# A change to a kernel

A Trainium2 kernel in raw Bass. Each change is traced through the code before it is run; then its result is given, and at the end why.

## The inputs

From the reference program:

~~~python
kernel_name = 'mk_flamingo_gated_d2_seqx_r8_99fe43'
~~~

The reference program's inputs, by name, type and shape:

~~~text
x: float32 [4, 512, 128]
ctx_1024: float32 [4, 77, 128]
g_xattn: float32 [2]
g_ffn: float32 [2]
L0_xattn_Wq: float32 [128, 128]
L0_xattn_bq: float32 [128]
L0_xattn_Wkv: float32 [128, 256]
L0_xattn_bkv: float32 [256]
L0_xattn_Wp: float32 [128, 128]
L0_xattn_bp: float32 [128]
L0_ffn_router_W: float32 [128, 8]
L0_ffn_router_b: float32 [8]
L0_ffn_ln_g: float32 [8, 128]
L0_ffn_ln_b: float32 [8, 128]
L0_ffn_W1: float32 [8, 128, 512]
L0_ffn_b1: float32 [8, 512]
L0_ffn_W2: float32 [8, 512, 128]
L0_ffn_b2: float32 [8, 128]
L1_xattn_wq: float32 [128, 128]
L1_xattn_bq: float32 [128]
L1_xattn_wk: float32 [128, 128]
L1_xattn_bk: float32 [128]
L1_xattn_wv: float32 [128, 128]
L1_xattn_bv: float32 [128]
L1_xattn_wo: float32 [128, 128]
L1_xattn_bo: float32 [128]
L1_ffn_gate_w: float32 [8, 128]
L1_ffn_correction_bias: float32 [8]
L1_ffn_Wg: float32 [8, 128, 64]
L1_ffn_Wu: float32 [8, 128, 64]
L1_ffn_Wd: float32 [8, 64, 128]
L1_ffn_Wg_s: float32 [128, 64]
L1_ffn_Wu_s: float32 [128, 64]
L1_ffn_Wd_s: float32 [64, 128]
~~~

## The kernel

This version passes the check below. Parts that the changes do not touch are left out, as marked.

~~~python
import concourse.bass as bass
from concourse import mybir
from contextlib import ExitStack
F32 = mybir.dt.float32
F32R = mybir.dt.float32r
I32 = mybir.dt.int32
ALU = mybir.AluOpType
ACT = mybir.ActivationFunctionType
AX = mybir.AxisListType
HP = 64
P = 128
B = 4
T = 4
Q = T * P
L = 2
S = 77
HD = 8
G = 4
HG = 4
H = G * HG
GW = HG * HD
KG = HG * S
C = -(-KG // P)
E = 8
# ... lines 25 to 33 left out
R = N + P
# ... lines 35 to 37 left out
R_BK, R_BQ, R_BV, R_B1, R_LNG, R_LNB, R_GW = 0, 8, 16, 18, 50, 58, 66
ROWS = 74
CH = [(c * P) % S for c in range(C)]
def build(nc, I, out):
    ctx = ExitStack()
    with ctx:
        def sb(name, shape, dt=F32):
            return ctx.enter_context(nc.sbuf_tensor(name, shape, dt))
        def sem(name):
            return ctx.enter_context(nc.semaphore(name))
        X = sb("X", [P, B * T, P])
        xn = sb("xn", [P, B * T, P])
        ctx_sb = sb("ctx_sb", [S, B, P])
        rows = sb("rows", [ROWS, P])
        cols = sb("cols", [P, ROWS])
        wq0 = sb("wq0", [P, P])
        wkv0 = sb("wkv0", [P, 2 * P])
        wnat = sb("wnat", [P, 4, P])
        wT = sb("wT", [P, 4, P])
        wv = sb("wv", [P, L, P])
        wp = sb("wp", [P, L, P])
        wpx = sb("wpx", [P, L, P])
        wkS = sb("wkS", [P, L, G, P])
        wqS = sb("wqS", [P, L, G, P])
        gains = sb("gains", [P, 4])
        tg = sb("tg", [P, 4])
        bpb = sb("bpb", [P, L, P])
        bpx = sb("bpx", [P, L, P])
        bvb = sb("bvb", [P, L, P])
# ... lines 67 to 72 left out
        wu1 = sb("wu1", [P, PAIRS + 1, P])
        wd1 = sb("wd1", [P, PAIRS + 1, P])
# ... lines 75 to 81 stand in the diff
        kst = sb("kst", [P, L, G, B * S])
# ... lines 83 to 90 stand in the diff
        rden = sb("rden", [P, Q])
        oT = sb("oT", [P, Q])
# ... lines 93 to 96 left out
        rt = sb("rt", [P, 3 * T])
        xa = sb("xa", [P, T, P])
        xh = sb("xh", [P, 2, T, P])
# ... lines 100 to 107 stand in the diff
        t4 = sb("t4", [P, T])
        e2 = sb("e2", [P, T])
# ... lines 110 to 112 left out
        both = sb("both", [P, T, E])
        before = sb("before", [P, T + 1, E])
# ... lines 115 to 122 left out
        earlier = sb("earlier", [P, P])
# ... lines 124 to 127 left out
        tileI = sb("tileI", [P, NT], I32)
        tileno = sb("tileno", [P, NT])
# ... lines 130 to 136 stand in the diff
        past = sb("past", [P, NT, E])
        eT = sb("eT", [P, NT])
# ... lines 139 to 144 left out
        xgT = flatPr[:, 8 * P:10 * P].rearrange("p (i n) -> p i n", i=2)
        hid = flatPr[:, 10 * P:(10 + 2 * FC) * P].rearrange("p (i c n) -> p i c n", i=2, c=FC)
# ... lines 147 to 172 stand in the diff
        k4_ready, mx_ps, mx_done, mt_ps, mz_sb = (sem(n) for n in (
            "k4_ready", "mx_ps", "mx_done", "mt_ps", "mz_sb"))
        s_ps, p_sb, pv_done, ot_sb, proj_ps, res_done = (sem(n) for n in (
            "s_ps", "p_sb", "pv_done", "ot_sb", "proj_ps", "res_done"))
        b1_ps, b1_sb, w1_scaled, bias_sb = (sem(n) for n in ("b1_ps", "b1_sb", "w1_scaled", "bias_sb"))
        xa_ready, xa_ps, xa_sb, lg_ps, dif_sb, e2_sb, both_sb, place_ps, row_sb = (sem(n) for n in (
            "xa_ready", "xa_ps", "xa_sb", "lg_ps", "dif_sb", "e2_sb", "both_sb", "place_ps", "row_sb"))
        scattered = [sem(f"scattered{b}") for b in range(B)]
        idle_zero, tails_sp, tails_act = (sem(n) for n in ("idle_zero", "tails_sp", "tails_act"))
        count_ps, table_sb, get_sb = (sem(n) for n in ("count_ps", "table_sb", "get_sb"))
        xg_in = [sem(f"xg_in{i}") for i in range(4)]
        y_st = [sem(f"y_st{i}") for i in range(4)]
        t_ps, xg_sb, wc_sb, h_ps, a_sb, y_ps, yo_sb = (sem(n) for n in (
            "t_ps", "xg_sb", "wc_sb", "h_ps", "a_sb", "y_ps", "yo_sb"))
        gates_zero = sem("gates_zero")
        gathered = [sem(f"gathered{i}") for i in range(B)]
        combined = sem("combined")
        n3_ready, t3_ps, t3_sb, l3_ps, l3_sb, e3_sb, c3_sb, c3_ps, c3h_sb, c3l_sb = (sem(n) for n in (
            "n3_ready", "t3_ps", "t3_sb", "l3_ps", "l3_sb", "e3_sb", "c3_sb", "c3_ps", "c3h_sb", "c3l_sb"))
        g_ps, u_ps, c_ps, sg_sb, su_sb, h3_sb, y3_ps, x_out = (sem(n) for n in (
            "g_ps", "u_ps", "c_ps", "sg_sb", "su_sb", "h3_sb", "y3_ps", "x_out"))
        stored = sem("stored")
        LN = L * B
        block = ctx.enter_context(nc.Block())
        def tails(eng, experts, done):
            eng.wait_ge(table_sb, 1)
            for e in experts:
                row = eng.value_load(tailI[0:1, e:e + 1], min_val=0, max_val=E * R)
# ... lines 201 to 210 stand in the diff
                sp.dma_start(w12[:, e, W2_AT:W2_AT + FF].rearrange("p (c n) -> p c n", c=FC),
                             I["L0_ffn_W2"][e].rearrange("(c p) n -> p c n", p=P)).then_inc(w2_in, 16)
            sp.dma_start(w12[:, :, B2_AT:B2_AT + P],
                         I["L0_ffn_b2"].rearrange("(o e) n -> o e n", o=1).broadcast_to([P, E, P])).then_inc(b2_in, 16)
            sp.wait_ge(zeroed, 4)
            for w, name in ((wg1, "L1_ffn_Wg"), (wu1, "L1_ffn_Wu")):
                sp.dma_start(w[:, 0:PAIRS, :].rearrange("p a (e i) -> p (a e) i", e=2),
                             I[name].rearrange("e d i -> d e i")).then_inc(m1w_in, 16)
                sp.dma_start(w[:, PAIRS, 0:I1], I[name + "_s"]).then_inc(m1w_in, 16)
            for two in range(2):
                sp.dma_start(wd1[I1 * two:I1 * (two + 1), 0:PAIRS, :],
                             I["L1_ffn_Wd"].rearrange("(a e) i n -> e i a n", e=2)[two]).then_inc(m1w_in, 16)
            sp.dma_start(wd1[0:I1, PAIRS, :], I["L1_ffn_Wd_s"]).then_inc(m1w_in, 16)
            sp.wait_ge(consts, 1)
            sp.dma_start(xs_dram[E * R:E * R + P, :], zero[:, :]).then_inc(idle_zero, 16)
            tails(sp, range(0, E, 2), tails_sp)
            def load_tile(i, ring):
                row = sp.value_load(offsetI[0:1, bass.ds(i, 1)], min_val=0, max_val=E * R)
                sp.dma_start(xg[:, ring, :], xs_dram[bass.ds(row, P), :]).then_inc(xg_in[ring], 16)
            sp.wait_ge(table_sb, 1)
            for b in range(B):
                sp.wait_ge(scattered[b], 16 * 2 * T)
            sp.wait_ge(idle_zero, 16)
            sp.wait_ge(tails_sp, 16 * (E // 2))
            sp.wait_ge(tails_act, 16 * (E // 2))
            def store_tile(i, ring):
                sp.wait_ge(yo_sb, i + 1)
                sp.dma_start(y_dram[bass.ds(i * P, P), :], yo[:, ring, :]).then_inc(y_st[ring], 16)
# ... lines 239 to 258 left out
        def _(pool):
            n = [0]
            def link(ins):
                n[0] += 1
                ins.then_inc(pstep, 1)
                pool.wait_ge(pstep, n[0])
            pool.memset(rows[:, :], 0.0).then_inc(zeroed, 1)
            pool.wait_ge(zeroed, 1)
            pool.memset(rows[0:8, 3 * GW:P], -1.0).then_inc(zeroed, 1)
            link(pool.memset(ident[:, :], 0.0))
            link(pool.affine_select(out=ident[:, :], in_=ident[:, :], compare_op=ALU.not_equal, fill=1.0,
                                    base=0, pattern=[[-1, P]], channel_multiplier=1))
            link(pool.memset(wg1[:, PAIRS, I1:P], 0.0))
            link(pool.memset(wu1[:, PAIRS, I1:P], 0.0))
            pool.memset(wd1[I1:P, PAIRS, :], 0.0).then_inc(zeroed, 2)
            pool.wait_ge(zeroed, 4)
            link(pool.memset(maskK[:, :, :], 1.0))
            for r in range(3):
                m = maskK[GW * r:GW * (r + 1), :, :]
                link(pool.affine_select(out=m, in_=m, compare_op=ALU.is_ge, fill=0.0, base=0,
                                        pattern=[[0, G], [-HD, HG]], channel_multiplier=1))
                link(pool.affine_select(out=m, in_=m, compare_op=ALU.is_ge, fill=0.0, base=HD - 1,
                                        pattern=[[0, G], [HD, HG]], channel_multiplier=-1))
            m = maskK[3 * GW:P, :, :]
            link(pool.affine_select(out=m, in_=m, compare_op=ALU.is_equal, fill=0.0, base=0,
                                    pattern=[[-HG, G], [-1, HG]], channel_multiplier=1))
            link(pool.memset(maskV[:, :, :], 1.0))
            for c in range(C):
                m = maskV[:, c, :].rearrange("p (g h d) -> p g h d", g=G, h=HG)
                link(pool.affine_select(out=m, in_=m, compare_op=ALU.is_ge, fill=0.0, base=P * c,
# ... lines 289 to 297 stand in the diff
                                    pattern=[[1, P]], channel_multiplier=-1))
            link(pool.iota(regionI[:, :], pattern=[[R, E]], base=0, channel_multiplier=0))
            link(pool.tensor_copy(region[:, :], regionI[:, :]))
            link(pool.iota(tileI[:, :], pattern=[[1, NT]], base=0, channel_multiplier=0))
# ... lines 302 to 304 left out
            for r in (0, 32, 64, 96):
                m = pick[r:r + E, :, :].rearrange("p a (e i) -> p a e i", e=2)
# ... lines 307 to 317 stand in the diff
                    o = K4[:, s % 2, g, 0:KG].rearrange("p (h k) -> p h k", h=HG)
                    k = kst[:, l, g, S * b:S * (b + 1)]
# ... lines 320 to 332 stand in the diff
                        pool.wait_ge(row_sb, b + 1)
                    for k in range(2):
                        pool.indirect_dma_start(
                            out=xs_dram, in_=xh[:, b % 2, t, :], in_offset=None,
# ... lines 337 to 352 stand in the diff
            def gather(b):
                for t in range(T):
                    for k, dst in enumerate((y1, y2)):
                        pool.indirect_dma_start(
                            out=dst[:, T * b + t, :], in_=y_dram, out_offset=None,
                            in_offset=bass.IndirectOffsetOnAxis(ap=getI[:, k, T * b + t:T * b + t + 1], axis=0),
# ... lines 359 to 372 stand in the diff
            bkv = I["L0_xattn_bkv"].rearrange("(g h x) -> g h x", g=G, h=HG)
            for r in range(3):
# ... lines 375 to 383 stand in the diff
            eng.dma_start(rows[R_B1:R_B1 + E * FC, :], I["L0_ffn_b1"].rearrange("e (c p) -> (e c) p", p=P)).then_inc(rows_in, 16)
# ... lines 385 to 395 stand in the diff
            eng.dma_start(bpb[:, 1, :], I["L1_xattn_bo"].rearrange("(o n) -> o n", o=1).broadcast_to([P, P])).then_inc(small_in, 16)
# ... lines 397 to 422 stand in the diff
                    eng.wait_ge(s_ps, G * C * (s - 1))
                eng.activation(Z[3 * GW:3 * GW + H, s % 2, :, :],
                               ps[3 * GW:3 * GW + H, F, :].unsqueeze(1).broadcast_to([H, G, Q]),
                               ACT.Copy).then_inc(mz_sb, 1)
            def exps(s, c, g):
                i = G * C * s + G * c + g
                n = C * s + c
                eng.wait_ge(s_ps, i + 1)
                if n >= 2 and g == 0:
                    eng.wait_ge(pv_done, n - 1)
                eng.activation(Pr[:, n % 2, g, :], ps[:, S0 + i % 2, :], ACT.Exp, scale=SCALE).then_inc(p_sb, 1)
            def route_copy(b):
                eng.wait_ge(xa_ps, b + 1)
                eng.activation(xaT[:, :], ps[:, RB, :], ACT.Copy).then_inc(xa_sb, 1)
# ... lines 437 to 439 left out
            def scale_w1(s):
                eng.wait_ge(b1_ps, s + 1)
                for e in (2 * s, 2 * s + 1):
                    w = w12[:, e, W1_AT:W1_AT + FF]
                    eng.activation(w, w, ACT.Copy, scale=cols[:, R_LNG + e:R_LNG + e + 1]).then_inc(w1_scaled, 1)
            def mix_copy(b):
                eng.wait_ge(t3_ps, b + 1)
                eng.activation(x3T[:, b, :], ps[:, RB, :], ACT.Copy).then_inc(t3_sb, 1)
# ... lines 448 to 450 left out
            def mix_gates(b):
                eng.wait_ge(c3_ps, b + 1)
                at = b % 2 * HP
# ... lines 454 to 459 left out
            def attention(l):
                s0 = l * B
# ... lines 462 to 489 left out
                        mix_gates(p)
            attention(0)
# ... lines 492 to 497 stand in the diff
                    eng.wait_ge(y_ps, i - 1)
                for c in range(FC):
                    ins = eng.activation(hid[:, par, c, :], ps[:, HB + par, P * c:P * (c + 1)], ACT.Gelu,
                                         bias=wcur[:, ring, B1_AT + c:B1_AT + c + 1])
# ... lines 502 to 519 left out
        @block.tensor
        def _(pe):
# ... lines 522 to 548 stand in the diff
                    pe.wait_ge(mz_sb, s)
                for t in range(T):
                    ins = nc.tensor.transpose(ps[:, F, P * t:P * (t + 1)], xn[:, T * (s % B) + t, :], ident[:, :])
# ... lines 552 to 557 stand in the diff
                ins.then_inc(v_ps, 1)
            def front_q(s, g):
# ... lines 560 to 562 left out
                if g == 1 and 2 <= s < B:
                    pe.wait_ge(b1_sb, s - 1)
# ... lines 565 to 579 stand in the diff
                       K4[0:3 * GW, s % 2, g, 0:KG]).then_inc(mx_ps, 1)
            def front_m(s):
                pe.wait_ge(mx_done, T * G * (s + 1))
                for t in range(T):
                    ins = mm(ps[:, F, P * t:P * (t + 1)], mpad[:, t, :], ident[:, :])
                ins.then_inc(mt_ps, 1)
            def scores(s, c, g):
                i = G * C * s + G * c + g
                if c == 0 and g == 0:
# ... lines 589 to 595 stand in the diff
                if c == 0:
                    pe.wait_ge(v_sb, s + 1)
                    if s:
                        pe.wait_ge(res_done, s)
                for bank, w in ((O, V4[:, s % 2, c, :]), (D, maskV[:, c, :])):
# ... lines 601 to 605 left out
            def w1_bias(s):
                pe.wait_ge(mx_done, T * G * min(s + 2, B))
                pe.wait_ge(w1_in, 16 * E)
# ... lines 609 to 676 left out
            def attention(l):
                s0 = l * B
# ... lines 679 to 735 left out
            route_logits(B - 1)
# ... lines 737 to 742 stand in the diff
                    pe.wait_ge(xg_sb, i - 1)
                nc.tensor.transpose(ps[:, TX + par, 0:P], xg[:, ring, :], ident[:, :]).then_inc(t_ps, 1)
# ... lines 745 to 753 left out
            def tile_out(i, par, ring):
# ... lines 755 to 757 left out
                for c in range(FC):
# ... lines 759 to 765 stand in the diff
            for u in range(1, 5):
# ... lines 767 to 785 left out
            pe.wait_ge(m1w_in, M1W)
            pe.wait_ge(p_sb, G * C * LN)
            pe.wait_ge(res_done, LN)
# ... lines 789 to 802 left out
        def _(dve):
            n = [0]
            def link(ins):
                n[0] += 1
                ins.then_inc(dstep, 1)
                dve.wait_ge(dstep, n[0])
            def rsqrt(m):
                v, y, t = ve[:, 0:m], rs[:, 0:m], rt[:, 0:m]
# ... lines 811 to 820 stand in the diff
                link(ins)
# ... lines 822 to 824 left out
                link(dve.tensor_scalar(ve[:, 0:m], mv[:, 0:m, 1], EPS, None, ALU.add))
            def scaled(m, dst, src, at=0):
                for t in range(m):
                    ins = dve.tensor_scalar(dst(t), src(t), mv[:, t, 0:1], rs[:, at + t:at + t + 1], ALU.subtract, ALU.mult)
                return ins
            def norm(m, dst, src):
                moments(m, src)
                rsqrt(m)
# ... lines 833 to 898 stand in the diff
                if s >= 2:
# ... lines 900 to 914 stand in the diff
                    dve.wait_ge(mx_ps, T * G * s + j + 1)
                    at = 3 * GW + HG * g
                    dve.tensor_reduce(mpad[:, t, at:at + HG], ps[:, F + j % 3, 0:KG].rearrange("p (h k) -> p h k", h=HG),
                                      AX.X, ALU.max).then_inc(mx_done, 1)
            def normalise(s):
                dve.wait_ge(pv_done, C * (s + 1))
# ... lines 921 to 923 left out
                dve.tensor_tensor(oT[:, :], ps[:, O, :], rden[:, :], ALU.mult).then_inc(ot_sb, 1)
            def residual(s):
# ... lines 926 to 928 left out
                dve.wait_ge(bias_sb, s + 1)
                ins = dve.tensor_tensor(xb, xb, ps[:, D, :].rearrange("p (t n) -> p t n", t=T), ALU.add)
                ins.then_inc(res_done, 1)
            def b1_copy(s):
                dve.wait_ge(b1_ps, s + 1)
                j = R_B1 + 2 * FC * s
                dve.tensor_tensor(w12[:, 2 * s:2 * s + 2, B1_AT:B1_AT + FC],
                                  ps[:, F + 2, 0:2 * FC].rearrange("p (e c) -> p e c", e=2),
                                  cols[:, j:j + 2 * FC].rearrange("p (e c) -> p e c", e=2), ALU.add).then_inc(b1_sb, 1)
            def route_norms(b):
                dve.wait_ge(res_done, b + 1)
                if b >= 2:
                    dve.wait_ge(scattered[b - 2], 16 * 2 * T)
# ... lines 942 to 991 left out
            def mix_choice(b):
# ... lines 993 to 1008 left out
                at = b % 2 * HP
                dve.tensor_tensor(gpad[:, :, at:at + E], ex[:, :, :], t4[:, :].unsqueeze(2).broadcast_to([P, T, E]),
                                  ALU.mult).then_inc(c3_sb, 1)
            def mix_gates(b):
                dve.wait_ge(c3h_sb, b + 1)
                at = b % 2 * HP
# ... lines 1015 to 1017 left out
            def mix_pair(i):
# ... lines 1019 to 1024 left out
                dve.tensor_tensor(h, sg[:, i % 2, :], ps[:, U3 + i % 2, :], ALU.mult).then_inc(su_sb, 1)
                dve.wait_ge(su_sb, i + 1)
                if a < PAIRS:
                    dve.wait_ge(c_ps, b * PAIRS + a + 1)
                    dve.tensor_tensor(h, h, ps[:, C3, :], ALU.mult).then_inc(h3_sb, 1)
                else:
                    dve.tensor_copy(rt[:, 0:1], rs[:, 0:1]).then_inc(h3_sb, 1)
            def mix_residual(b):
                dve.wait_ge(y3_ps, b + 1)
                xb = X[:, T * b:T * (b + 1), :]
                dve.scalar_tensor_tensor(out=xb, in0=ps[:, Y3 + b % 2, :].rearrange("p (t n) -> p t n", t=T),
                                         scalar=tg[:, 3:4], in1=xb, op0=ALU.mult, op1=ALU.add).then_inc(x_out, 1)
            def combine(b):
                dve.wait_ge(gathered[b], 16 * 2 * T)
                for y, w in ((y1, w_first), (y2, w_second)):
                    for t in range(T):
                        x = X[:, T * b + t, :]
                        ins = dve.scalar_tensor_tensor(out=x, in0=y[:, T * b + t, :], scalar=w[:, b, t:t + 1], in1=x,
                                                       op0=ALU.mult, op1=ALU.add)
                    if y is y1:
                        link(ins)
                ins.then_inc(combined, 1)
                dve.wait_ge(combined, b + 1)
                norm(T, lambda t: xn[:, T * b + t, :], lambda t: X[:, T * b + t, :]).then_inc(xn_ready, 1)
# ... lines 1049 to 1064 stand in the diff
                        b1_copy(s)
                    residual(s)
                    (route_norms if l == 0 else mix_norm)(s - s0)
                for s in range(s0, s0 + B):
                    more, prev = s + 1 < s0 + B, s > s0
                    p = s - s0 - 1
                    if prev:
# ... lines 1072 to 1079 stand in the diff
                        for t in range(T):
                            maxima(s + 1, t)
                    if prev:
                        (route_choice if l == 0 else mix_choice)(p)
                    if l == 1 and s + 2 < s0 + B:
# ... lines 1085 to 1091 left out
            dve.wait_ge(count_ps, 1)
            link(dve.tensor_copy(count[:, :], ps[:, RB, 0:E]))
# ... lines 1094 to 1101 stand in the diff
                                   tileno[:, :].unsqueeze(2).broadcast_to(k), ALU.is_le))
            link(dve.tensor_reduce(eT[:, :], past[:, :, :], AX.X, ALU.add))
            link(dve.tensor_tensor(past[:, :, :], past[:, :, :], tiles[:, :].unsqueeze(1).broadcast_to(k), ALU.mult))
            link(dve.tensor_reduce(sT[:, :], past[:, :, :], AX.X, ALU.add))
            link(dve.tensor_tensor(sT[:, :], tileno[:, :], sT[:, :], ALU.subtract))
# ... lines 1107 to 1121 left out
            def tile_out(i, par, ring, turn):
# ... lines 1123 to 1125 left out
                dve.tensor_tensor(yo[:, ring, :], ps[:, YB + par, 0:P], wcur[:, ring, B2_AT:B2_AT + P],
                                  ALU.add).then_inc(yo_sb, 1)
            dve.wait_ge(w1_scaled, E)
            dve.wait_ge(b1_sb, B)
            dve.wait_ge(w2_in, 16 * E)
# ... lines 1131 to 1136 stand in the diff
                                          op0=ALU.mult, op1=ALU.subtract))
            k = [P, B * T, E]
            flat = lambda a: a[:, :, :, :].rearrange("p b t e -> p (b t) e")
            link(dve.tensor_tensor(flat(place), flat(place), begin[:, :].unsqueeze(1).broadcast_to(k), ALU.add))
# ... lines 1141 to 1192 left out
~~~

## The check

Each version is built for the chip and then run in the instruction-level simulator with its race detector on. The run must end, and the outputs must be finite and agree with the reference within bounds. A version can fail by a data race, a semaphore race, a deadlock, NaN or inf, wrong values, a read of memory that it has not written, or a refusal by the build. The simulator fills memory that was never written with NaN and refuses most reads of bytes that still belong to an earlier tile. The race detector takes semaphore waits and drains, with what follows from them, as order. Queue order serves between TensorE's matmuls and transposes, except in the row-tile case below; on another engine it does not order a compute instruction's write after an earlier compute instruction's read, whatever the distance. It also counts as data races, when nothing orders them, two engines on one PSUM bank and 32-partition quadrant, reads included; two matmuls from different row tiles of one tiling mode into one bank and quadrant; and two Pool instructions in which different Q7 cores both read or both write the same 16 partitions, the cores being counted from each operand's start partition. A wait on an engine's compute instruction covers its earlier compute instructions. Most reads of SBUF or PSUM bytes last written under another tensor's name are refused, padding included.

## Change 1, to the kernel above

~~~diff
--- before.py
+++ after.py
@@ -75,7 +75,7 @@
         ident = sb("ident", [P, P])
         maskK = sb("maskK", [P, G, HG])
         maskV = sb("maskV", [P, C, P])
-        tri = sb("tri", [P, E, E])
+        tri = {m: sb(f"tri{m}", [P, T, m, m]) for m in (E, E // 2)}
         pick = sb("pick", [P, PAIRS, P])
         pickr = sb("pickr", [P, PAIRS, P], F32R)
         ctxT = sb("ctxT", [P, B, 3, S])
@@ -83,8 +83,8 @@
         K4 = sb("K4", [P, 2, G, C * P], F32R)
         V4 = sb("V4", [P, 2, C, P])
         Z = sb("Z", [P, 2, G, Q], F32R)
-        qhi = sb("qhi", [P, G, Q], F32R)
-        khi = qhi[:, :, 0:B * S]
+        khi = Z[:, 1, :, 0:B * S]
+        qf = sb("qf", [P, G, Q])
         xT = sb("xT", [P, Q])
         mpad = sb("mpad", [P, T, P])
         Pr = sb("Pr", [P, 2, G, Q])
@@ -100,8 +100,8 @@
         xaT = sb("xaT", [P, Q])
         lg = sb("lg", [P, T, E])
         lw = sb("lw", [P, T, E])
-        cmpa = sb("cmpa", [P, T, E, E])
-        cmpb = sb("cmpb", [P, T, E, E])
+        cmpa = sb("cmpa", [P, T * E * E])
+        cmpb = sb("cmpb", [P, T * E * E])
         rank = sb("rank", [P, T, E])
         gsc = sb("gsc", [P, T, E // 2])
         l1 = sb("l1", [P, T])
@@ -130,7 +130,7 @@
         count = sb("count", [P, E])
         tilesI = sb("tilesI", [P, E], I32)
         tiles = sb("tiles", [P, E])
-        tri8 = sb("tri8", [P, E, E])
+        sumtri = sb("sumtri", [P, E, E])
         begin = sb("begin", [P, E])
         end = sb("end", [P, E])
         tailI = sb("tailI", [P, E], I32)
@@ -147,26 +147,30 @@
         flatW = wcur[:, :, :].rearrange("p i w -> p (i w)")
         y1 = flatW[:, 0:N].rearrange("p (t n) -> p t n", n=P)
         y2 = flatW[:, N:2 * N].rearrange("p (t n) -> p t n", n=P)
-        gpad = sb("gpad", [P, T, P])
         cwT = sb("cwT", [P, B // 2, Q], F32R)
         w2flat = w12[:, :, :].rearrange("p e w -> p (e w)")
         part = lambda i, m, mem: mem[:, i * Q:(i + m) * Q].rearrange("p (a q) -> p a q", q=Q)
         x3T = part(0, B, w2flat)
         hT = part(B, 2 * (PAIRS + 1), w2flat)
+        gpad = w2flat[:, 14 * Q:15 * Q].rearrange("p (t n) -> p t n", t=T)
         sg = part(0, 2, flatPr)
         ps = ctx.enter_context(nc.psum_tensor("ps", [P, 8, 512], F32))
         S0, O, D, F, RB = 0, 2, 3, 4, 7
+        KB = (O, D, F + 2, RB)
+        K1 = 3 * GW + H
         QB = (F, F + 2, F + 1, F)
         G3, U3, C3, Y3 = 0, F, F + 2, O
         TX, HB, YB = 0, 2, 4
         xs_dram = nc.dram_tensor("expert_rows", [(E + 1) * R, P], F32).ap()
         y_dram = nc.dram_tensor("expert_out", [NT * P, P], F32).ap()
         x_in = [sem(f"x_in{b}") for b in range(B)]
-        ctx_in, rows_in, attw_in, small_in, w1_in, w2_in, b2_in, m1w_in = (sem(n) for n in (
-            "ctx_in", "rows_in", "attw_in", "small_in", "w1_in", "w2_in", "b2_in", "m1w_in"))
+        ctx_in, rows_in, attw_in, attw1_in, small_in, w1_in, w2_in, b2_in, m1w_in = (sem(n) for n in (
+            "ctx_in", "rows_in", "attw_in", "attw1_in", "small_in", "w1_in", "w2_in", "b2_in", "m1w_in"))
         zeroed = sem("zeroed")
         consts = sem("consts")
-        setup_ps, setup_sb, setup_act = sem("setup_ps"), sem("setup_sb"), sem("setup_act")
+        cols_ps, ctx_ps, wt_ps, prep_sb, tg_sb, k_ps, kh_sb, k_sb, bv_ps, bpx_sb, wv_sb = (sem(n) for n in (
+            "cols_ps", "ctx_ps", "wt_ps", "prep_sb", "tg_sb", "k_ps", "kh_sb", "k_sb", "bv_ps", "bpx_sb", "wv_sb"))
+        xh_sb = sem("xh_sb")
         dstep, astep, pstep = sem("dstep"), sem("astep"), sem("pstep")
         xn_ready, xt_ps, xt_sb, v_ps, v_sb, q_ps, qh_sb, z_sb = (sem(n) for n in (
             "xn_ready", "xt_ps", "xt_sb", "v_ps", "v_sb", "q_ps", "qh_sb", "z_sb"))
@@ -201,10 +205,16 @@
                 eng.dma_start(xs_dram[bass.ds(row, P), :], zero[:, :]).then_inc(done, 16)
         @block.sync
         def _(sp):
-            for b in range(B):
+            def load_x(b):
                 sp.dma_start(X[:, T * b:T * (b + 1), :],
                              I["x"][b].rearrange("(t p) d -> p t d", p=P)).then_inc(x_in[b], 16)
+            load_x(0)
             sp.dma_start(ctx_sb[:, :, :], I["ctx_1024"].rearrange("b k d -> k b d")).then_inc(ctx_in, 16)
+            sp.dma_start(wkv0[:, :], I["L0_xattn_Wkv"]).then_inc(attw_in, 16)
+            sp.dma_start(wq0[:, :], I["L0_xattn_Wq"]).then_inc(attw_in, 16)
+            sp.dma_start(wp[:, 0, :], I["L0_xattn_Wp"]).then_inc(attw_in, 16)
+            for b in range(1, B):
+                load_x(b)
             for e in range(E):
                 sp.dma_start(w12[:, e, W1_AT:W1_AT + FF], I["L0_ffn_W1"][e]).then_inc(w1_in, 16)
             for e in range(E):
@@ -289,9 +299,10 @@
                                         pattern=[[0, G], [-S, HG], [0, HD]], channel_multiplier=1))
                 link(pool.affine_select(out=m, in_=m, compare_op=ALU.is_ge, fill=0.0, base=S - 1 - P * c,
                                         pattern=[[0, G], [S, HG], [0, HD]], channel_multiplier=-1))
-            link(pool.memset(tri[:, :, :], 1.0))
-            link(pool.affine_select(out=tri[:, :, :], in_=tri[:, :, :], compare_op=ALU.is_gt, fill=0.0, base=0,
-                                    pattern=[[1, E], [-1, E]], channel_multiplier=0))
+            for m in (E, E // 2):
+                link(pool.memset(tri[m][:, :, :, :], 1.0))
+                link(pool.affine_select(out=tri[m][:, :, :, :], in_=tri[m][:, :, :, :], compare_op=ALU.is_gt, fill=0.0,
+                                        base=0, pattern=[[0, T], [1, m], [-1, m]], channel_multiplier=0))
             link(pool.memset(ones[:, :], 1.0))
             link(pool.memset(zero[:, :], 0.0))
             link(pool.affine_select(out=earlier[:, :], in_=ones[:, :], compare_op=ALU.is_gt, fill=0.0, base=0,
@@ -307,11 +318,10 @@
                 link(pool.affine_select(out=m, in_=m, compare_op=ALU.not_equal, fill=1.0, base=0,
                                         pattern=[[-2, PAIRS], [-1, 2], [0, I1]], channel_multiplier=1))
             link(pool.memset(mpad[:, :, :], 0.0))
-            link(pool.memset(gpad[:, :, :], 0.0))
             pool.tensor_copy(pickr[:, :, :], pick[:, :, :]).then_inc(consts, 1)
             def keys(s):
                 l, b = divmod(s, B)
-                pool.wait_ge(setup_sb, 3 + l)
+                pool.wait_ge(k_sb, G * (l + 1))
                 if s >= 2:
                     pool.wait_ge(s_ps, G * C * (s - 1))
                 for g in range(G):
@@ -320,13 +330,19 @@
                     pool.tensor_tensor(o, k.unsqueeze(1).broadcast_to([P, HG, S]),
                                        maskK[:, g, :].unsqueeze(2).broadcast_to([P, HG, S]),
                                        ALU.mult).then_inc(k4_ready, 1)
+                pool.wait_ge(k4_ready, G * (s + 1))
             def add_bias(s):
                 l, b = divmod(s, B)
-                if l == 0:
-                    pool.wait_ge(setup_sb, 5)
+                pool.wait_ge(bpx_sb, l + 1)
                 pool.wait_ge(xn_ready, s + 1)
                 xb = X[:, T * b:T * (b + 1), :]
                 pool.tensor_tensor(xb, xb, bpx[:, l, :].unsqueeze(1).broadcast_to([P, T, P]), ALU.add).then_inc(bias_sb, 1)
+                pool.wait_ge(bias_sb, s + 1)
+            def q_lower(s, g):
+                pool.wait_ge(qh_sb, G * s + g + 1)
+                z = Z[GW:2 * GW, s % 2, g, :]
+                pool.tensor_tensor(z, qf[GW:2 * GW, g, :], z.bitcast(F32), ALU.subtract).then_inc(z_sb, 1)
+                pool.wait_ge(z_sb, G * s + g + 1)
             def scatter(b):
                 for t in range(T):
                     if t == 0:
@@ -337,16 +353,22 @@
                             out_offset=bass.IndirectOffsetOnAxis(ap=rowI[:, k, b, t:t + 1], axis=0),
                         ).then_inc(scattered[b], 16)
             keys(0)
+            for g in range(G):
+                q_lower(0, g)
             keys(1)
             add_bias(0)
             add_bias(1)
-            keys(2)
-            for s in range(1, B):
+            for s in range(B):
                 if s + 1 < B:
+                    for g in range(G):
+                        q_lower(s + 1, g)
+                    keys(s + 2)
+                if 1 <= s and s + 1 < B:
                     add_bias(s + 1)
-                keys(s + 2)
-                scatter(s - 1)
+                if s >= 1:
+                    scatter(s - 1)
             scatter(B - 1)
+            keys(B + 1)
             pool.wait_ge(get_sb, 1)
             for u in range(4):
                 pool.wait_ge(y_st[u], 16 * len(range(u, NT, 4)))
@@ -359,14 +381,20 @@
                         ).then_inc(gathered[b], 16)
             gather(0)
             pool.memset(cwT[:, :, :].bitcast(F32), 0.0).then_inc(gates_zero, 1)
+            pool.wait_ge(gates_zero, 1)
+            for g in range(G):
+                q_lower(B, g)
             gather(1)
             add_bias(B)
             add_bias(B + 1)
-            gather(2)
-            gather(3)
-            for s in range(B + 1, 2 * B - 1):
-                keys(s + 1)
-                add_bias(s + 1)
+            for s in range(B, 2 * B - 1):
+                for g in range(G):
+                    q_lower(s + 1, g)
+                if s > B:
+                    add_bias(s + 1)
+                if s + 2 < 2 * B:
+                    keys(s + 2)
+                    gather(s + 2 - B)
         @block.scalar
         def _(eng):
             eng.wait_ge(zeroed, 2)
@@ -375,9 +403,9 @@
                 dst = slice(GW * r, GW * (r + 1))
                 eng.dma_start(rows[R_BK:R_BK + G, dst].rearrange("g (h d) -> g h d", h=HG),
                               bkv[:, :, 0:HD]).then_inc(rows_in, 16)
-                eng.dma_start(rows[R_BK + G:R_BK + 2 * G, dst], I["L1_xattn_bk"].rearrange("(g x) -> g x", g=G)).then_inc(rows_in, 16)
-                eng.dma_start(rows[R_BQ:R_BQ + G, dst], I["L0_xattn_bq"].rearrange("(g x) -> g x", g=G)).then_inc(rows_in, 16)
-                eng.dma_start(rows[R_BQ + G:R_BQ + 2 * G, dst], I["L1_xattn_bq"].rearrange("(g x) -> g x", g=G)).then_inc(rows_in, 16)
+            for at, n in ((R_BK + G, "L1_xattn_bk"), (R_BQ, "L0_xattn_bq"), (R_BQ + G, "L1_xattn_bq")):
+                eng.dma_start(rows[at:at + G, 0:3 * GW].rearrange("g (r x) -> g r x", r=3),
+                              I[n].rearrange("(g o x) -> g o x", g=G, o=1).broadcast_to([G, 3, GW])).then_inc(rows_in, 16)
             eng.dma_start(rows[R_BV:R_BV + 1, :].rearrange("o (h d) -> o h d", h=H),
                           I["L0_xattn_bkv"].rearrange("(o h x) -> o h x", o=1, h=H)[:, :, HD:2 * HD]).then_inc(rows_in, 16)
             eng.dma_start(rows[R_BV + 1:R_BV + 2, :], I["L1_xattn_bv"].rearrange("(o n) -> o n", o=1)).then_inc(rows_in, 16)
@@ -385,11 +413,6 @@
             eng.dma_start(rows[R_LNG:R_LNG + E, :], I["L0_ffn_ln_g"]).then_inc(rows_in, 16)
             eng.dma_start(rows[R_LNB:R_LNB + E, :], I["L0_ffn_ln_b"]).then_inc(rows_in, 16)
             eng.dma_start(rows[R_GW:R_GW + E, :], I["L1_ffn_gate_w"]).then_inc(rows_in, 16)
-            eng.dma_start(wq0[:, :], I["L0_xattn_Wq"]).then_inc(attw_in, 16)
-            eng.dma_start(wkv0[:, :], I["L0_xattn_Wkv"]).then_inc(attw_in, 16)
-            eng.dma_start(wp[:, 0, :], I["L0_xattn_Wp"]).then_inc(attw_in, 16)
-            for i, n in enumerate(("wq", "wk", "wv", "wo")):
-                eng.dma_start(wnat[:, i, :], I["L1_xattn_" + n]).then_inc(attw_in, 16)
             for i, (n, j) in enumerate((("g_xattn", 0), ("g_ffn", 2))):
                 eng.dma_start(gains[:, j:j + 2], I[n].rearrange("(o n) -> o n", o=1).broadcast_to([P, 2])).then_inc(small_in, 16)
             eng.dma_start(bpb[:, 0, :], I["L0_xattn_bp"].rearrange("(o n) -> o n", o=1).broadcast_to([P, P])).then_inc(small_in, 16)
@@ -397,26 +420,33 @@
             eng.dma_start(rb[:, :], I["L0_ffn_router_b"].rearrange("(o n) -> o n", o=1).broadcast_to([P, E])).then_inc(small_in, 16)
             eng.dma_start(cb[:, :], I["L1_ffn_correction_bias"].rearrange("(o n) -> o n", o=1).broadcast_to([P, E])).then_inc(small_in, 16)
             eng.dma_start(rw[:, :], I["L0_ffn_router_W"]).then_inc(small_in, 16)
+            for i, n in enumerate(("wq", "wk", "wv", "wo")):
+                eng.dma_start(wnat[:, i, :], I["L1_xattn_" + n]).then_inc(attw1_in, 16)
             eng.wait_ge(small_in, 16 * 7)
-            eng.activation(tg[:, :], gains[:, :], ACT.Tanh).then_inc(setup_act, 1)
-            for l in range(L):
-                eng.wait_ge(setup_ps, 4 + l)
+            eng.activation(tg[:, :], gains[:, :], ACT.Tanh).then_inc(tg_sb, 1)
+            def key_rows(l):
                 for g in range(G):
-                    ins = eng.activation(khi[2 * GW:3 * GW, g, :], ps[2 * GW:3 * GW, F + g, 0:B * S], ACT.Identity,
-                                         bias=cols[2 * GW:3 * GW, R_BK + G * l + g:R_BK + G * l + g + 1])
-                ins.then_inc(setup_act, 1)
-                if l == 0:
-                    eng.wait_ge(setup_sb, 3)
+                    eng.wait_ge(k_ps, G * l + g + 1)
+                    bias = cols[:, R_BK + G * l + g:R_BK + G * l + g + 1]
+                    eng.activation(kst[:, l, g, :], ps[:, KB[g], 0:B * S], ACT.Identity, bias=bias)
+                    third = slice(2 * GW, 3 * GW)
+                    eng.activation(khi[third, g, :], ps[third, KB[g], 0:B * S], ACT.Identity,
+                                   bias=bias[third]).then_inc(kh_sb, 1)
+            key_rows(0)
             def x_copy(s):
                 eng.wait_ge(xt_ps, s + 1)
                 eng.activation(xT[:, :], ps[:, F, :], ACT.Copy).then_inc(xt_sb, 1)
             def q_upper(s, g):
                 l = s // B
                 eng.wait_ge(q_ps, G * s + g + 1)
+                if s >= 2:
+                    eng.wait_ge(s_ps, G * C * (s - 1))
                 if s >= 1:
                     eng.wait_ge(z_sb, G * (s - 1) + g + 1)
-                eng.activation(qhi[GW:2 * GW, g, :], ps[GW:2 * GW, QB[g], :], ACT.Identity,
-                               bias=cols[GW:2 * GW, R_BQ + G * l + g:R_BQ + G * l + g + 1]).then_inc(qh_sb, 1)
+                bias = cols[:, R_BQ + G * l + g:R_BQ + G * l + g + 1]
+                eng.activation(Z[0:3 * GW, s % 2, g, :], ps[0:3 * GW, QB[g], :], ACT.Identity, bias=bias[0:3 * GW])
+                eng.activation(qf[GW:2 * GW, g, :], ps[GW:2 * GW, QB[g], :], ACT.Identity,
+                               bias=bias[GW:2 * GW]).then_inc(qh_sb, 1)
             def m_rows(s):
                 eng.wait_ge(mt_ps, s + 1)
                 if s >= 2:
@@ -492,6 +522,7 @@
             route_copy(B - 1)
             route_exp(B - 1)
             tails(eng, range(1, E, 2), tails_act)
+            key_rows(1)
             def gelu(i, par, ring):
                 eng.wait_ge(h_ps, i + 1)
                 if not isinstance(i, int) or i >= 2:
@@ -522,27 +553,20 @@
             def mm(o, w, x, start=True, stop=True):
                 return nc.tensor.matmul(o, w, x, start=start, stop=stop)
             pe.wait_ge(pstep, 2)
-            pe.wait_ge(rows_in, 16 * 18)
-            nc.tensor.transpose(ps[:, F, 0:ROWS], rows[:, :], ident[0:ROWS, 0:ROWS]).then_inc(setup_ps, 1)
+            pe.wait_ge(rows_in, 16 * 12)
+            nc.tensor.transpose(ps[:, F, 0:ROWS], rows[:, :], ident[0:ROWS, 0:ROWS]).then_inc(cols_ps, 1)
             pe.wait_ge(ctx_in, 16)
             for b in range(B):
                 ins = nc.tensor.transpose(ps[:, F + 1, S * b:S * (b + 1)], ctx_sb[:, b, :], ident[0:S, 0:S])
-            ins.then_inc(setup_ps, 1)
-            pe.wait_ge(attw_in, 16 * 7)
-            for i in range(4):
-                ins = nc.tensor.transpose(ps[:, F + 2, P * i:P * (i + 1)], wnat[:, i, :], ident[:, :])
-            ins.then_inc(setup_ps, 1)
-            for l in range(L):
-                pe.wait_ge(setup_sb, 2 + l)
+            ins.then_inc(ctx_ps, 1)
+            def key_products(l):
+                pe.wait_ge(prep_sb, l + 1)
                 for g in range(G):
-                    ins = mm(ps[:, F + g, 0:B * S], wkS[:, l, g, :],
-                             ctxT[:, :, 0, :])
-                ins.then_inc(setup_ps, 1)
-            pe.wait_ge(setup_sb, 4)
-            for l in range(L):
-                ins = mm(ps[:, F, P * l:P * (l + 1)], bvb[:, l, :], wp[:, l, :])
-            ins.then_inc(setup_ps, 1)
-            pe.wait_ge(setup_sb, 5)
+                    mm(ps[:, KB[g], 0:B * S], wkS[:, l, g, :], ctxT[:, :, 0, :]).then_inc(k_ps, 1)
+                mm(ps[:, S0, 0:P], bvb[:, l, :], wp[:, l, :]).then_inc(bv_ps, 1)
+                pe.wait_ge(kh_sb, G * (l + 1))
+                pe.wait_ge(bpx_sb, l + 1)
+            key_products(0)
             def front_x(s):
                 pe.wait_ge(xn_ready, s + 1)
                 if s % B:
@@ -552,6 +576,7 @@
                 ins.then_inc(xt_ps, 1)
             def front_v(s):
                 l, b = divmod(s, B)
+                pe.wait_ge(wv_sb, l + 1)
                 rep = ctxT[:, b, :, :].rearrange("p r k -> p (r k)")
                 for c in range(C):
                     ins = mm(ps[:, F + 1, P * c:P * (c + 1)], rep[:, CH[c]:CH[c] + P], wv[:, l, :])
@@ -565,15 +590,17 @@
                 if g == 2:
                     pe.wait_ge(v_sb, s + 1)
                 if g == 3:
-                    pe.wait_ge(z_sb, G * s + 1)
+                    pe.wait_ge(qh_sb, G * s + 1)
                 mm(ps[:, QB[g], :], wqS[:, l, g, :], xT[:, :]).then_inc(q_ps, 1)
             def front_mx(s, t):
                 for g in range(G):
                     j = G * t + g
                     if t == 0:
                         pe.wait_ge(k4_ready, G * s + g + 1)
+                    if t == 0:
+                        pe.wait_ge(z_sb, G * s + g + 1)
                     if j < 3:
-                        pe.wait_ge(z_sb, G * (s + 1))
+                        pe.wait_ge(qh_sb, G * (s + 1))
                     else:
                         pe.wait_ge(mx_done, T * G * s + j - 2)
                     mm(ps[:, F + j % 3, 0:KG], Z[0:3 * GW, s % 2, g, P * t:P * (t + 1)],
@@ -589,7 +616,8 @@
                     pe.wait_ge(mz_sb, s + 1)
                 if i >= 2:
                     pe.wait_ge(p_sb, i - 1)
-                mm(ps[:, S0 + i % 2, :], K4[:, s % 2, g, P * c:P * (c + 1)], Z[:, s % 2, g, :]).then_inc(s_ps, 1)
+                mm(ps[:, S0 + i % 2, :], K4[0:K1, s % 2, g, P * c:P * (c + 1)],
+                   Z[0:K1, s % 2, g, :]).then_inc(s_ps, 1)
             def pv(s, c):
                 n = C * s + c
                 pe.wait_ge(p_sb, G * (n + 1))
@@ -737,6 +765,12 @@
             route_places(B - 1)
             pe.wait_ge(row_sb, B)
             mm(ps[:, RB, 0:E], ones[:, :], before[:, T, :]).then_inc(count_ps, 1)
+            pe.wait_ge(attw1_in, 16 * 4)
+            pe.wait_ge(res_done, B)
+            for i in range(4):
+                ins = nc.tensor.transpose(ps[:, F + 1, P * i:P * (i + 1)], wnat[:, i, :], ident[:, :])
+            ins.then_inc(wt_ps, 1)
+            key_products(1)
             def tile_x(i, par, ring, turn):
                 pe.wait_ge(xg_in[ring], (turn + 1) * 16)
                 if not isinstance(i, int) or i >= 2:
@@ -759,7 +793,6 @@
                     ins = mm(ps[:, YB + par, 0:P], hid[:, par, c, :],
                              wcur[:, ring, W2_AT + P * c:W2_AT + P * (c + 1)], c == 0, c == FC - 1)
                 ins.then_inc(y_ps, 1)
-            pe.wait_ge(res_done, B)
             tile_x(0, 0, 0, 0)
             tile_x(1, 1, 1, 0)
             tile_hidden(0, 0, 0)
@@ -811,10 +844,9 @@
                 link(dve.tensor_scalar(y.bitcast(I32), v.bitcast(I32), -0.5, float(RSQRT_GUESS),
                                        ALU.mult, ALU.add))
                 for _ in range(3):
-                    link(dve.tensor_tensor(t, y, y, ALU.mult))
+                    link(dve.scalar_tensor_tensor(out=t, in0=y, scalar=-0.5, in1=y, op0=ALU.mult, op1=ALU.mult))
                     link(dve.tensor_tensor(t, t, v, ALU.mult))
-                    link(dve.tensor_scalar(t, t, -0.5, 1.5, ALU.mult, ALU.add))
-                    link(dve.tensor_tensor(y, y, t, ALU.mult))
+                    link(dve.scalar_tensor_tensor(out=y, in0=t, scalar=1.5, in1=y, op0=ALU.add, op1=ALU.mult))
             def moments(m, src):
                 for t in range(m):
                     ins = dve.bn_stats(st6w[:, t, :], src(t))
@@ -833,66 +865,48 @@
                 return scaled(m, dst, src)
             def ranks(x, m, into):
                 k = [P, T, m, m]
-                a, c = cmpa[:, :, 0:m, 0:m], cmpb[:, :, 0:m, 0:m]
-                xi = x.unsqueeze(3).broadcast_to(k)
-                xj = x.unsqueeze(2).broadcast_to(k)
-                dve.tensor_tensor(a, xj, xi, ALU.is_gt)
-                link(dve.tensor_tensor(c, xj, xi, ALU.is_equal))
-                link(dve.tensor_tensor(c, c, tri[:, 0:m, 0:m].unsqueeze(1).broadcast_to(k), ALU.mult))
-                link(dve.tensor_tensor(a, a, c, ALU.add))
-                link(dve.tensor_reduce(into, a, AX.X, ALU.add))
+                a, c = cmpa[:, 0:T * m * m], cmpb[:, 0:T * m * m]
+                shaped = a.rearrange("p (t i j) -> p t i j", t=T, i=m)
+                link(dve.tensor_tensor(shaped, x.unsqueeze(2).broadcast_to(k), x.unsqueeze(3).broadcast_to(k), ALU.subtract))
+                link(dve.scalar_tensor_tensor(out=c, in0=a, scalar=0.0, in1=tri[m][:, :, :, :].rearrange("p t i j -> p (t i j)"),
+                                              op0=ALU.is_ge, op1=ALU.mult))
+                link(dve.scalar_tensor_tensor(out=a, in0=a, scalar=0.0, in1=c, op0=ALU.is_gt, op1=ALU.max))
+                link(dve.tensor_reduce(into, shaped, AX.X, ALU.add))
             dve.memset(wkS[:, :, :, 3 * GW:P], 0.0)
             dve.memset(wqS[:, :, :, 3 * GW:P], 0.0)
-            dve.memset(Z[:, :, :, :].bitcast(F32), 0.0)
-            dve.memset(qhi[:, :, :].bitcast(F32), 0.0)
-            dve.memset(K4[:, :, :, :].bitcast(F32), 0.0)
-            dve.wait_ge(zeroed, 1)
-            dve.memset(rt[:, :], 0.0).then_inc(setup_sb, 1)
-            def norm_slot(s):
-                b = s % B
+            link(dve.memset(K4[:, :, :, KG:C * P].bitcast(F32), 0.0))
+            dve.wait_ge(x_in[0], 16)
+            norm(T, lambda t: xn[:, t, :], lambda t: X[:, t, :]).then_inc(xn_ready, 1)
+            for b in range(1, B):
                 dve.wait_ge(x_in[b], 16)
-                norm(T, lambda t: xn[:, T * b + t, :], lambda t: X[:, T * b + t, :]).then_inc(xn_ready, 1)
-            norm_slot(0)
-            dve.wait_ge(setup_ps, 1)
+            norm(3 * T, lambda t: xn[:, T + t, :], lambda t: X[:, T + t, :]).then_inc(xn_ready, 3)
+            dve.wait_ge(cols_ps, 1)
             link(dve.tensor_copy(cols[:, :], ps[:, F, 0:ROWS]))
-            dve.wait_ge(setup_ps, 2)
+            dve.wait_ge(ctx_ps, 1)
             dve.tensor_copy(ctxT[:, :, :, :], ps[:, F + 1, 0:B * S].rearrange("p (b k) -> p b k", b=B)
                             .unsqueeze(2).broadcast_to([P, B, 3, S]))
-            dve.wait_ge(setup_ps, 3)
-            link(dve.tensor_copy(wT[:, :, :], ps[:, F + 2, :].rearrange("p (i n) -> p i n", i=4)))
+            dve.wait_ge(attw_in, 16 * 3)
             kv0 = wkv0[:, :].rearrange("p (g h x) -> p g h x", g=G, h=HG)
-            for g in range(G):
-                rep = [P, 3, HG, HD]
-                for dst, src in ((wkS[:, 0], kv0[:, g, :, 0:HD]),
-                                 (wqS[:, 0], wq0[:, GW * g:GW * (g + 1)].rearrange("p (h d) -> p h d", h=HG)),
-                                 (wkS[:, 1], wT[:, 1, GW * g:GW * (g + 1)].rearrange("p (h d) -> p h d", h=HG)),
-                                 (wqS[:, 1], wT[:, 0, GW * g:GW * (g + 1)].rearrange("p (h d) -> p h d", h=HG))):
-                    dve.tensor_copy(dst[:, g, 0:3 * GW].rearrange("p (r h d) -> p r h d", r=3, h=HG),
-                                    src.unsqueeze(1).broadcast_to(rep))
-            dve.tensor_copy(wv[:, 0, :].rearrange("p (g h d) -> p g h d", g=G, h=HG), kv0[:, :, :, HD:2 * HD])
-            dve.tensor_copy(wv[:, 1, :], wT[:, 2, :])
-            dve.tensor_copy(wp[:, 1, :], wT[:, 3, :])
-            for l in range(L):
-                ins = dve.tensor_copy(bvb[:, l, :], cols[:, R_BV + l:R_BV + l + 1].broadcast_to([P, P]))
-            ins.then_inc(setup_sb, 1)
-            for l in range(L):
-                dve.wait_ge(setup_ps, 4 + l)
-                dve.wait_ge(setup_act, 2 + l)
+            def stack(l, wk, wq):
+                for dst, src in ((wkS, wk), (wqS, wq)):
+                    for g in range(G):
+                        dve.tensor_copy(dst[:, l, g, 0:3 * GW].rearrange("p (r h d) -> p r h d", r=3, h=HG),
+                                        src(g).unsqueeze(1).broadcast_to([P, 3, HG, HD]))
+                return dve.tensor_copy(bvb[:, l, :], cols[:, R_BV + l:R_BV + l + 1].broadcast_to([P, P]))
+            def lower_keys(l):
                 for g in range(G):
-                    ins = dve.scalar_tensor_tensor(out=kst[:, l, g, :], in0=ps[:, F + g, 0:B * S],
-                                                   scalar=cols[:, R_BK + G * l + g:R_BK + G * l + g + 1],
-                                                   in1=khi[:, g, :].bitcast(F32), op0=ALU.add, op1=ALU.subtract)
-                ins.then_inc(setup_sb, 1)
-            dve.wait_ge(setup_ps, 6)
-            dve.wait_ge(setup_act, 1)
-            for l in range(L):
+                    dve.wait_ge(kh_sb, G * l + g + 1)
+                    k = kst[2 * GW:3 * GW, l, g, :]
+                    dve.tensor_tensor(k, k, khi[2 * GW:3 * GW, g, :].bitcast(F32), ALU.subtract).then_inc(k_sb, 1)
+                dve.wait_ge(tg_sb, 1)
                 dve.tensor_scalar(wpx[:, l, :], wp[:, l, :], tg[:, l:l + 1], None, ALU.mult)
-            link(dve.tensor_tensor(bpb[:, :, :], ps[:, F, 0:L * P].rearrange("p (l n) -> p l n", l=L), bpb[:, :, :], ALU.add))
-            for l in range(L):
-                ins = dve.tensor_scalar(bpx[:, l, :], bpb[:, l, :], tg[:, l:l + 1], None, ALU.mult)
-            ins.then_inc(setup_sb, 1)
-            dve.wait_ge(setup_sb, 5)
-            link(dve.memset(qhi[2 * GW:3 * GW, :, :].bitcast(F32), 0.0))
+                dve.wait_ge(bv_ps, l + 1)
+                link(dve.tensor_tensor(bpb[:, l, :], ps[:, S0, 0:P], bpb[:, l, :], ALU.add))
+                dve.tensor_scalar(bpx[:, l, :], bpb[:, l, :], tg[:, l:l + 1], None, ALU.mult).then_inc(bpx_sb, 1)
+            stack(0, lambda g: kv0[:, g, :, 0:HD],
+                  lambda g: wq0[:, GW * g:GW * (g + 1)].rearrange("p (h d) -> p h d", h=HG)).then_inc(prep_sb, 1)
+            dve.tensor_copy(wv[:, 0, :].rearrange("p (g h d) -> p g h d", g=G, h=HG), kv0[:, :, :, HD:2 * HD]).then_inc(wv_sb, 1)
+            lower_keys(0)
             dve.wait_ge(consts, 1)
             def v_mask(s):
                 dve.wait_ge(v_ps, s + 1)
@@ -900,15 +914,6 @@
                     dve.wait_ge(pv_done, C * (s - 1))
                 dve.tensor_tensor(V4[:, s % 2, :, :], ps[:, F + 1, 0:C * P].rearrange("p (c n) -> p c n", c=C),
                                   maskV[:, :, :], ALU.mult).then_inc(v_sb, 1)
-            def z_rows(s, g):
-                l = s // B
-                dve.wait_ge(qh_sb, G * s + g + 1)
-                if s >= 2:
-                    dve.wait_ge(s_ps, G * C * (s - 1))
-                dve.scalar_tensor_tensor(out=Z[0:3 * GW, s % 2, g, :], in0=ps[0:3 * GW, QB[g], :],
-                                         scalar=cols[0:3 * GW, R_BQ + G * l + g:R_BQ + G * l + g + 1],
-                                         in1=qhi[0:3 * GW, g, :].bitcast(F32),
-                                         op0=ALU.add, op1=ALU.subtract).then_inc(z_sb, 1)
             def maxima(s, t):
                 for g in range(G):
                     j = G * t + g
@@ -1049,16 +1054,10 @@
             def attention(l):
                 s0 = l * B
                 v_mask(s0)
-                for g in range(G):
-                    z_rows(s0, g)
-                if l == 0:
-                    for b in range(1, B):
-                        dve.wait_ge(x_in[b], 16)
-                    norm(3 * T, lambda t: xn[:, T + t, :], lambda t: X[:, T + t, :]).then_inc(xn_ready, 3)
-                else:
-                    combine(1)
                 for t in range(T):
                     maxima(s0, t)
+                if l == 1:
+                    combine(1)
                 def finish(s):
                     normalise(s)
                     if l == 0:
@@ -1072,8 +1071,6 @@
                         finish(s - 1)
                     if more:
                         v_mask(s + 1)
-                        for g in range(G):
-                            z_rows(s + 1, g)
                     if l == 1 and prev:
                         mix_logits(p)
                     if more:
@@ -1094,8 +1091,8 @@
             dve.tensor_tensor(tailI[:, :], count[:, :], region[:, :], ALU.add)
             link(dve.tensor_scalar(tilesI[:, :], count[:, :], 1.0 / P, (P - 1) / P - 0.498, ALU.mult, ALU.add))
             link(dve.tensor_copy(tiles[:, :], tilesI[:, :]))
-            link(dve.tensor_tensor(tri8[:, :, :], tri[:, :, :], tiles[:, :].unsqueeze(1).broadcast_to([P, E, E]), ALU.mult))
-            link(dve.tensor_reduce(begin[:, :], tri8[:, :, :], AX.X, ALU.add))
+            link(dve.tensor_tensor(sumtri[:, :, :], tri[E][:, 0, :, :], tiles[:, :].unsqueeze(1).broadcast_to([P, E, E]), ALU.mult))
+            link(dve.tensor_reduce(begin[:, :], sumtri[:, :, :], AX.X, ALU.add))
             link(dve.tensor_tensor(end[:, :], begin[:, :], tiles[:, :], ALU.add))
             k = [P, NT, E]
             link(dve.tensor_tensor(past[:, :, :], end[:, :].unsqueeze(1).broadcast_to(k),
@@ -1131,6 +1128,13 @@
             dve.wait_ge(b2_in, 16)
             for i in range(3):
                 weights(i, i)
+            dve.wait_ge(wt_ps, 1)
+            link(dve.tensor_copy(wT[:, :, :], ps[:, F + 1, :].rearrange("p (i n) -> p i n", i=4)))
+            dve.tensor_copy(wp[:, 1, :], wT[:, 3, :])
+            cols_of = lambda i: lambda g: wT[:, i, GW * g:GW * (g + 1)].rearrange("p (h d) -> p h d", h=HG)
+            stack(1, cols_of(1), cols_of(0)).then_inc(prep_sb, 1)
+            dve.tensor_copy(wv[:, 1, :], wT[:, 2, :]).then_inc(wv_sb, 1)
+            lower_keys(1)
             tile_x(0, 0)
             tile_x(1, 1)
             link(dve.scalar_tensor_tensor(out=begin[:, :], in0=begin[:, :], scalar=float(P), in1=region[:, :],
~~~

### Trace

1. Hunks in order.
- Buffers: `tri` becomes two tensors `[P,T,m,m]`; `qhi` goes; `khi` becomes a view of Z slot 1; `qf` is new; `cmpa`/`cmpb` are flat; `tri8` becomes `sumtri`; `gpad` becomes a view of `w2flat`.
- Constants and semaphores: `KB=(2,3,6,7)` and `K1=112` are new. `setup_*` splits into `cols_ps`, `ctx_ps`, `wt_ps`, `prep_sb`, `tg_sb`, `k_ps`, `kh_sb`, `k_sb`, `bv_ps`, `bpx_sb`, `wv_sb`. `attw1_in` and `xh_sb` are new.
- SP: layer-0 attention weights are loaded here, after `load_x(0)`.
- Pool: `tri` per m; no `gpad` memset; `keys` waits on `k_sb`; `add_bias` waits on `bpx_sb`; `q_lower` is new; both main loops are reordered.
- ACT: bias rows loaded with broadcasts; `key_rows(0)` early and `key_rows(1)` after the tails; `q_upper` writes Z and qf.
- PE: `key_products(0)` in setup; weight transposes and `key_products(1)` after the count product; `scores` contracts 112 rows.
- DVE: shorter rsqrt and ranks; memsets of Z, qhi and part of K4 removed; `stack`, `lower_keys`; `z_rows` removed; layer-1 preparation after `weights(i, i)`.

2. DMA counts. `rows_in`: 3 for bkv, 3 for the broadcast biases, 2 for bv, 1 for b1 and 3 for ln_g, ln_b and gate_w make 12, matching `16 * 12`. `attw_in`: wkv0, wq0 and wp make 3, matching DVE's `16 * 3`. PE reads `wp[:, 0, :]` after `prep_sb` 1, which DVE raises after its `attw_in` wait. `attw1_in`: 4, matching. `small_in`: gains 2, bpb 2, rb, cb, rw make 7, matching.

3. Do all bytes of Z and K4 read by `scores` have a writer now that the Z memset is gone? GW = 32, so 3*GW = 96 and K1 = 112. Z rows 0:96 come from `q_upper`, and rows 96:112 from `m_rows`. K4 columns 0:308 come from `keys` on all 128 partitions, and columns 308:384 from `dve.memset(K4[:, :, :, KG:C * P]...)`. `front_mx` reads only Z rows 0:96. Closed.

4. Can `khi` inside Z slot 1 be overwritten by `q_upper(1, g)` while DVE still reads it? DVE reads it in `lower_keys(0)`, before its `bpx_sb` increment. PE does `pe.wait_ge(bpx_sb, l + 1)` in `key_products(0)`, before any `front_q`, and ACT writes slot 1 only after `q_ps` 5. That wait chain orders the two.

5. Setup PSUM. The cols transpose is in bank 4 and ctx in bank 5; DVE copies both before `prep_sb`. Key products use banks 2, 3, 6, 7, and ACT's `kh_sb` covers both of its reads per bank. PE waits `kh_sb` 4 and `bpx_sb` 1 before it leaves setup, which also covers DVE's read of bank 0. The lower-key subtraction has both SBUF inputs at partition 64, so no quadrant mix arises.

6. Query path for s = 0. ACT writes Z[0:96] and qf[32:64] and increments `qh_sb`. Pool subtracts in place and increments `z_sb`. `front_q` with g = 3 reuses bank F after `qh_sb` 1, behind both ACT reads. `front_mx` waits `z_sb` g+1 before reading Z. The Q7 cores are kept apart by the new waits after `q_lower`, `keys` and `add_bias`. The Trainium skill's GPSIMD page warns that consecutive Pool instructions are no barrier between cores, and these waits answer that.

7. Pool order, run by hand for layer 0 with B = 4, G = 4, C = 3.
- Before the loop: `keys(0)` (`k_sb` 4), `q_lower(0, 0..3)`, `keys(1)` (`k_sb` 4), `add_bias(0)`, `add_bias(1)`; `bias_sb` = 2.
- s = 0: `q_lower(1, .)`, then `keys(2)`, which waits `k_sb` 4 and `s_ps` 12. `add_bias` is skipped.
- s = 1: `q_lower(2, .)`, `keys(3)` waits `s_ps` 24, `add_bias(2)` makes `bias_sb` = 3, `scatter(0)`.
- s = 2: `q_lower(3, .)`, then `keys(s + 2)` = `keys(4)`. Here `l, b = divmod(4, 4)` gives l = 1, so `pool.wait_ge(k_sb, G * (l + 1))` waits for 8. Only after it come `add_bias(3)` and `scatter(1)`.

8. Can `k_sb` reach 8 while Pool stands in `keys(4)`? Its only increments are in `lower_keys`, four per layer. `lower_keys(0)` gives 4. `lower_keys(1)` first does `dve.wait_ge(kh_sb, 5)`. ACT gives `kh_sb` 5 in `key_rows(1)` after `eng.wait_ge(k_ps, 5)`. PE gives `k_ps` 5 in `key_products(1)`, which follows `pe.wait_ge(res_done, B)`, that is 4.

9. Can `res_done` reach 4? It is incremented by `residual(s)`, once per slot, and `residual(3)` executes `dve.wait_ge(bias_sb, s + 1)`, which is 4. `bias_sb` comes only from `add_bias`, each call waiting for its own value. After s = 1 it is 3, and the fourth increment is `add_bias(3)`, queued on Pool behind `keys(4)`. The cycle closes: Pool waits `k_sb` 8, DVE's `lower_keys(1)` needs ACT's `kh_sb` 5, ACT needs PE's `k_ps` 5, PE needs `res_done` 4, DVE's `residual(3)` needs `bias_sb` 4, and that stands behind Pool's wait.

10. Does another path break the cycle? DVE is in program order and stands in `residual(3)`, well before its `dve.wait_ge(count_ps, 1)` and the layer-1 preparation. PE's `count_ps` also needs `row_sb` 4, the routing of slot 3. In the old code the same early `keys(4)` waited for `setup_sb` 4, given during setup, in place of `k_sb` 8, and `add_bias(3)` came before it. Both protections are gone. No schedule escapes, since every link is a plain wait on an in-order queue.

11. Remaining places. `q_upper(s)` for s >= 2 waits `s_ps` for the Z slot, and `z_sb` of s-1 for qf. The rsqrt rewrite gives t = -0.5*y*y*v, then y*(t+1.5), the same Newton step. In `ranks`, `is_ge` times `tri`, then max with `is_gt`, gives the same tie rule for finite inputs. `gpad` in `w2flat` has lost its zeros and only E columns per half are written in the printed lines; its readers are left out, and it belongs to layer 1, after the stall. The layer-1 wk/wq copies and `key_rows(1)` are likewise past the stall.

12. Weighing: steps 2 to 6 show setup and the first slots ordered, with every operand written. The stall of steps 7 to 9 is certain and falls in layer 0, before any layer-1 risk such as `gpad`. The forecast is that Pool stops in `keys(4)`, DVE in `residual(3)`, and the run never ends.

Verdict before the run: it deadlocks (chance of passing: 3 in 100).

### Result

The version failed with a data race.

~~~text
RaceCondition: Serialization hazard (Pool instruction with Q7 core 2 reading SBUF partitions 32-47 then Pool instruction with Q7 core 0 reading SBUF partitions 32-47): the earlier instruction completes at semaphore $162 >= 128 and engine Pool has only waited for $162 >= 0 when the current instruction issues; two Q7 cores both reading, or both writing, the same 16 SBUF partitions at the same time can corrupt data and hang the Pool engine (seen on trn2 hardware). Make the Pool engine wait for the earlier instruction's completion before it issues the current one.
Earlier instruction:
I-597 :  PL DMACopy out=[dt.float32@expert_rows_set:[[128, 19584], [1, 128]]] in=[dt.float32@xh_set+384:[[1024, 128], [1, 128]], dt.int32@rowI_set+19:[[32, 128], [1, 1]], R[Pool_last_index_595]] queue=qPoolDynamic mode=Copy oob_is_err=True cce_op=AluOpType.bypass single_packet=False ant_dge_precooked=False  update:S[scattered0]+=16
Current instruction:
I-599 :  PL TensorTensor wait:S[qh_sb]>=13 out=[dt.float32r@Z_set+133120:[[4096, 32], [1, 512]]] in=[dt.float32@qf_set+65536:[[2048, 32], [1, 512]], dt.float32@Z_set+133120:[[4096, 32], [1, 512]]] op=AluOpType.subtract  update:S[z_sb]++1
~~~

## Trying a fix

The message pairs I-597, the last DMA of `scatter(0)`, with I-599, `q_lower(3, 0)` (`qh_sb` 13). In the DMA partitions 32-47 fall to core 2; `q_lower` starts at `GW` = 32, giving them to core 0. Pool waits for the end of `keys`, `add_bias` and `q_lower`, but never for `scattered[0]` = 128. The new `q_lower` set this off. `gather(b)` before later `q_lower` calls has the same slip. A completion wait at the end of both helpers covers every caller. The cycle of steps 7 to 9 also stands: `keys(4)` waits for `k_sb` 8 ahead of `add_bias(3)` and of `scatter(1)`. It must follow `scatter(B - 1)`.

~~~diff
--- before.py
+++ after.py
@@ -353,4 +353,5 @@
                             out_offset=bass.IndirectOffsetOnAxis(ap=rowI[:, k, b, t:t + 1], axis=0),
                         ).then_inc(scattered[b], 16)
+                pool.wait_ge(scattered[b], 16 * 2 * T)
             keys(0)
             for g in range(G):
@@ -363,5 +364,6 @@
                     for g in range(G):
                         q_lower(s + 1, g)
-                    keys(s + 2)
+                    if s + 2 < B:
+                        keys(s + 2)
                 if 1 <= s and s + 1 < B:
                     add_bias(s + 1)
@@ -369,4 +371,5 @@
                     scatter(s - 1)
             scatter(B - 1)
+            keys(B)
             keys(B + 1)
             pool.wait_ge(get_sb, 1)
@@ -380,4 +383,5 @@
                             in_offset=bass.IndirectOffsetOnAxis(ap=getI[:, k, T * b + t:T * b + t + 1], axis=0),
                         ).then_inc(gathered[b], 16)
+                pool.wait_ge(gathered[b], 16 * 2 * T)
             gather(0)
             pool.memset(cwT[:, :, :].bitcast(F32), 0.0).then_inc(gates_zero, 1)
~~~

Each helper issues eight DMAs of 16, so 128 is reached without any further Pool work, and every later `q_lower` then follows them. With `keys(4)` after `scatter(3)`, `bias_sb` and `row_sb` reach 4, PE gets to `key_products(1)` and `k_sb` reaches 8. No new cycle shows in the printed queues. The main risks left are the unprinted readers of `gpad`, which lost its zeros, and races in layer 1 that the first message hid. Chance of passing: 70 in 100.

The patched version passed the check.

The run confirms the four hunks together; it tested none alone, and the patched version was not run on a chip. The patch cures both faults. It gives up the overlap of scatters and gathers with later Pool work, and the early `keys(4)`. In the printed order only `scatter(0)` needed its wait. The sentence that `gather(b)` before later `q_lower` calls "has the same slip" is wrong: `q_lower(B + b, 0)` waits for a `qh_sb` count that follows `front_x(B + b)`, which waits for the `xn_ready` of `combine(b)`, and `combine(b)` first waits for `gathered[b]` = 128. Some of the calls in that chain stand in left-out lines. The gather waits therefore add order that this hazard did not need. "It must follow `scatter(B - 1)`" is too strong: the printed cycle only needs `keys(4)` behind `add_bias(3)` and `scatter(1)`.

## Why change 1 failed

The check's rule on different Q7 cores and the same 16 partitions decides the race. Before the change, the printed Pool work after a scatter started at partition 0, so the cores matched without a wait. A chip is exposed too: the message says the overlap can corrupt data and hang the engine, as seen on trn2. The stall has its own rule: a wait must not stand on an in-order queue ahead of work that its increment needs.

The trace in hindsight. Step 6 went wrong. It said the Q7 cores "are kept apart by the new waits after `q_lower`, `keys` and `add_bias`". That list leaves out the indirect DMAs, although step 7's own order puts `scatter(0)` directly before `q_lower(3, .)`. Comparing start partition 0 with `GW` = 32 there would have shown the race.

Step 12 then called the stall the first failure. On Pool the race comes earlier, since `q_lower(3, 0)` precedes `keys(4)`.

The cycle of steps 7 to 10 holds in the printed code, but no run showed it by itself. The patched version does not have it, because `keys(s + 2)` is guarded with `if s + 2 < B:` and `keys(B)` comes after `scatter(B - 1)`.

To carry over. When a change adds or moves a Pool instruction, compare its start partitions with those of every Pool instruction, indirect DMAs included, that may still be running beside it. Where different Q7 cores would both read or both write the same 16 partitions, the later instruction must follow the earlier one's completion through a wait or an explicit drain, either directly or through a chain of waits over other engines.
